# A change to a kernel

A Trainium2 kernel in raw Bass. Each change is traced through the code before it is run; then its result is given, and at the end why.

## The inputs

From the reference program:

~~~python
kernel_name = 'mk_gps_d1_gnn_r8_1a441d'
~~~

The reference program's inputs, by name, type and shape:

~~~text
x: float32 [6250, 256]
src: int32 [100000]
dst: int32 [100000]
L0_gnn_weight: float32 [256, 256]
L0_gnn_attn_l: float32 [4, 64]
L0_gnn_attn_r: float32 [4, 64]
L0_mix_w_qkv: float32 [1536, 256]
L0_mix_w_out: float32 [256, 512]
L0_mix_b_out: float32 [256]
L0_ffn_router_w1: float32 [256, 128]
L0_ffn_router_b1: float32 [128]
L0_ffn_router_w2: float32 [128, 6]
L0_ffn_router_b2: float32 [6]
L0_ffn_expert_w1: float32 [6, 256, 256]
L0_ffn_expert_b1: float32 [6, 256]
L0_ffn_expert_w2: float32 [6, 256, 256]
L0_ffn_expert_b2: float32 [6, 256]
L0_ffn_expert_w3: float32 [6, 256, 256]
L0_ffn_expert_b3: float32 [6, 256]
~~~

## The kernel

This version passes the check below. Parts that the changes do not touch are left out, as marked.

~~~python
import concourse.bass as bass
from concourse import mybir
from contextlib import ExitStack
FP32 = mybir.dt.float32
FP32R = mybir.dt.float32r
I32 = mybir.dt.int32
ALU = mybir.AluOpType
ACT = mybir.ActivationFunctionType
AX = mybir.AxisListType
N, D = 6250, 256
GH, GC = 4, 64
MH, MC = 8, 64
MI = MH * MC
E, F, RH = 6, 256, 128
EPS = 1e-5
P = 125
T = N // P
KC = D // 128
CH = 5
CHUNKS = T // CH
XB = 4
PR = T // 2
KB, VB, LAG = 4, 3, 3
XTW = D + GH
GW = D + 2 * GH
SQ = MC + 1
Q = 10
SIZES = (4, 5, 5, 4, 4, 3)
ENDS = tuple(sum(SIZES[:g + 1]) for g in range(len(SIZES)))
GROUPS = len(SIZES)
RB = 4
SLOTS = 5
S = 128
HB = 2
REG = N + S
EP = 8
NT = (N + E * (S - 1)) // S
PAIRS = NT // HB
U = 7
U1 = 5
EL = 3
ROW = D + 6
C_NMR, C_R, C_W, C_TOK, C_POS = D, D + 1, D + 2, D + 4, D + 5
ROW1 = D + ROW
SKIP = 1 << 20
LW = KC * F
EW = 3 * LW
ROUNDS = 3 * E
AL_STEPS, R_STEPS = 6, 20
ROUTE_STEPS = (0, 1, 9, 14)
ROUTE = {end - 1: g for g, end in enumerate(ENDS)}
STATS_AT = {c: max(0, -(-(CH * c - 7) // 2)) for c in range(2, CHUNKS)}
PREP_EPS, PREP_BO, PREP_W = 1, 15, 20
POOL_C = 14
def group_of(i):
    return next(g for g in range(GROUPS) if i < ENDS[g])
def tiles_of(g):
    return range(2 * (ENDS[g] - SIZES[g]), 2 * ENDS[g])
def gps_layer(nc, x, src, dst, w_kv, w_q, w_oT, b_out, w_g, a_l, a_r, rw1, rb1, rw2, rb2,
              ew1, eb1, ew2, eb2, ew3, eb3, out):
    ctx = ExitStack()
    with ctx:
        def sb(name, shape, dt=FP32):
            return ctx.enter_context(nc.sbuf_tensor(name, shape, dt))
        def sem(name):
            return ctx.enter_context(nc.semaphore(name))
        def placed(name, shape, dt=FP32):
            at = -(-nc.sbuf_base // 32) * 32
            return sb(name, shape, dt), at
        def over(name, shape, at, dt=FP32):
            return nc.alloc_sbuf_tensor_at(name, shape, dt, offset=at)[:, :]
        xt_tab = nc.dram_tensor("xt_tab", (N, XTW), FP32, kind="Internal").ap()
        al_tab = nc.dram_tensor("al_tab", (N, GH), FP32, kind="Internal").ap()
        tab0 = nc.dram_tensor("tab0", (E * REG + S, ROW), FP32, kind="Internal").ap()
        tab1 = nc.dram_tensor("tab1", (E * REG + S, ROW1), FP32, kind="Internal").ap()
        wt_h = nc.dram_tensor("wt_h", (E, 128, EW), FP32, kind="Internal").ap()
        wt_l = nc.dram_tensor("wt_l", (E, 128, EW), FP32, kind="Internal").ap()
# ... lines 78 to 93 left out
        skip_rows = sb("skip_rows", [128, ROW1])
# ... lines 95 to 97 left out
        work = sb("work", [128, 6 * MI])
# ... lines 99 to 156 left out
        NTT = NT
        NM = -(-N // S)
# ... lines 159 to 170 left out
        tab_row = sb("tab_row", [1, 2, NTT], I32)
        tab_e = sb("tab_e", [1, 2, NTT], I32)
        fill = sb("fill", [1, 2, EP], I32)
        rb = [(arena, weight_in)[u >= U1][:, at:at + HB * ROW1].rearrange("p (b n) -> p b n", b=HB)
              for u in range(U) for at in (u % U1 * HB * ROW1,)]
        WT = HB * KC * S
        xe = staged[:, 0:2 * HB * D].rearrange("p (a b n) -> p a b n", a=2, b=HB)
        def halves(rows, at):
            return rows[:, at:at + WT].rearrange("p (b c n) -> p b c n", b=HB, c=KC)
        def rows_of(rows, at):
            return rows[:, at:at + HB * F].rearrange("p (b n) -> p b n", b=HB)
        hs1, hs2 = rows_of(work, 0), rows_of(work, HB * F)
        b3w = [rows_of(work, HB * F * (2 + b)) for b in range(2)]
        b3_sb = xring[:, 0:E * D]
# ... lines 185 to 187 left out
        in_h, h1_h, h2_h = [halves(now_h, WT * i) for i in range(3)]
        in_l, h1_l, h2_l = [halves(now_l, WT * i) for i in range(3)]
        be = [over(f"be{q}", [128, E * F], at) for q, at in enumerate((wkv_h_at, wkv_l_at))]
        kv_ps = [ctx.enter_context(nc.psum_tensor(f"kv_ps{b}", [128, 2 * MI], FP32)) for b in range(2)]
        pt = [ctx.enter_context(nc.psum_tensor(f"pt{b}", [128, 512], FP32)) for b in range(2)]
        xt_ps = ctx.enter_context(nc.psum_tensor("xt_ps", [128, 512], FP32))
        d_ps = ctx.enter_context(nc.psum_tensor("d_ps", [128, 512], FP32))
        def quad(bank):
            return bank[:, 0:WT].rearrange("p (b c n) -> p b c n", b=HB, c=KC)
        def two_rows(bank):
            return bank[:, 0:HB * F].rearrange("p (b n) -> p b n", b=HB)
# ... lines 199 to 204 left out
        tin_ps, th1_ps, th2_ps = quad(pt[0]), quad(pt[1]), quad(xt_ps)
        l1_ps, l2_ps = two_rows(banks[0]), two_rows(banks[1])
        l3_ps = [two_rows(banks[2 + b]) for b in range(2)]
# ... lines 208 to 236 left out
        cnt_done, tstep, tab_done, fill_out = sem("cnt_done"), sem("tstep"), sem("tab_done"), [sem(f"fill_out{k}") for k in range(2)]
        fill_ready = sem("fill_ready")
        r_in = [sem(f"r_in{u}") for u in range(U)]
        xe_done, tin_done, in_h_done, in_l_done = sem("xe_done"), sem("tin_done"), sem("in_h_done"), sem("in_l_done")
        l1_done, hs1_done, th1_done = sem("l1_done"), sem("hs1_done"), sem("th1_done")
        h1_h_done, h1_l_done = sem("h1_h_done"), sem("h1_l_done")
        l2_done, hs2_done, th2_done = sem("l2_done"), sem("hs2_done"), sem("th2_done")
        h2_h_done, h2_l_done = sem("h2_h_done"), sem("h2_l_done")
        l3_done, y_done, b3w_ready, b3w_done = sem("l3_done"), sem("y_done"), sem("b3w_ready"), sem("b3w_done")
        z_out = [sem(f"z_out{u}") for u in range(U)]
# ... lines 247 to 250 left out
        STORE = 16 * 3
        WIDE = (slice(0, 112), slice(112, P))
        def loaded(c):
            return x_in[c % XB], 32 * (c // XB + 1)
        def cv_tile(r):
            return 2 + 5 * r // 2
        def scattered(g):
            return 16 * sum(2 * SIZES[a] for a in range(g % RB, g + 1, RB))
        def experts(engine, regs, k, j):
            part = regs[(j // EL) % 2]
            engine.load(part, tab_e[0:1, k, j * HB:(j + EL) * HB])
            return [engine.snap(reg, min_val=0, max_val=E - 1) for reg in part]
        def expert_regs(engine, name):
            return [[engine.alloc_register(f"{name}{h}_{i}") for i in range(EL * HB)] for h in range(2)]
        def tiles(engine, k, regs, step):
            es = {}
            for j in range(-1, PAIRS + 2):
                if has(j) and j % EL == 0:
                    for i, e in enumerate(experts(engine, regs, k, j)):
                        es[j + i // HB, i % HB] = e
                step(j, es)
        def turn(n):
            return n // U
        def uses(u, n):
            return (n - u + U - 1) // U
        def has(j):
            return 0 <= j < PAIRS
        block = ctx.enter_context(nc.Block())
        @block.sync
        def _(sp):
            def chunks(w):
                return w.rearrange("(c p) n -> p c n", p=128)
            def wide(to, frm, signal):
                for part in WIDE:
                    sp.dma_start(to[part], frm[part]).then_inc(signal, 16)
            def put(r):
                e, at = r // 3, (r % 3) * LW
                for tab, half in ((wt_h, cv_h[r % 2].bitcast(FP32)), (wt_l, cv_l[r % 2])):
                    sp.dma_start(tab[e, :, at:at + LW], half).then_inc(cv_out[r % 2], 16)
            def take(r):
                sp.dma_start(cv_raw[r % 2].rearrange("p (c n) -> p c n", c=KC),
                             (ew1, ew2, ew3)[r % 3][r // 3].rearrange("(c p) n -> p c n", p=128)).then_inc(raw_in[r % 2], 16)
            def load_x(c):
                wide(xc[c % XB], x_t[:, c * CH:(c + 1) * CH, :], x_in[c % XB])
# ... lines 295 to 331 left out
            def load_x2(i):
                wide(x2in[:, i % SLOTS, :, :], x_t[:, 2 * i:2 * i + 2, :], x2_in[i % SLOTS])
# ... lines 334 to 337 left out
            for layer, b in enumerate((eb1, eb2)):
                sp.dma_start(be[layer], b.rearrange("e n -> (e n)").partition_broadcast(128)).then_inc(be_in, 16)
            for b in range(2):
                sp.wait_ge(cv_out[b], 16 * ROUNDS)
            for i in range(PR):
# ... lines 343 to 345 left out
                if i % 3 == 2 and i // 3 < E:
                    e = i // 3
                    sp.wait_ge(ma_done, i + 1)
                    for new, tab in ((we_h, wt_h), (we_l, wt_l)):
                        sp.dma_start(new[:, e * EW:(e + 1) * EW].bitcast(FP32), tab[e]).then_inc(we_in, 16)
            sp.wait_ge(y2_done, PR)
            sp.dma_start(b3_sb, eb3.rearrange("e n -> (e n)").partition_broadcast(128)).then_inc(b3_in, 16)
            sp.wait_ge(pool_c, POOL_C)
            for k in range(2):
                tab = (tab0, tab1)[k]
                sp.dma_start(tab[E * REG:E * REG + S, :], skip_rows[:, ROW1 - tab.shape[1]:ROW1]).then_inc(fill_out[k], 16)
            sp.wait_ge(fill_ready, 1)
            end_regs = [sp.alloc_register(f"end{e}") for e in range(E)]
            def fill_up(k):
                tab = (tab0, tab1)[k]
                rows = skip_rows[:, ROW1 - tab.shape[1]:ROW1]
                sp.load(end_regs, fill[0:1, k, 0:E])
                for reg in end_regs:
                    end = sp.snap(reg, min_val=0, max_val=(E - 1) * REG + N)
                    sp.dma_start(tab[bass.ds(end, S), :], rows).then_inc(fill_out[k], 16)
            fill_up(0)
            sp.wait_ge(tab_done, 1)
            sp.wait_ge(fill_out[0], 16 * (E + 1))
            for g in range(GROUPS - RB, GROUPS):
                sp.wait_ge(sc_out[g % RB], scattered(g))
            def load(k, j):
                tab = (tab0, tab1)[k]
                n = k * PAIRS + j
                for h in range(HB):
                    first = sp.value_load(tab_row[0:1, k, j * HB + h:j * HB + h + 1], min_val=0, max_val=E * REG)
                    if h == 0 and turn(n) > 0:
                        sp.wait_ge(z_out[n % U], turn(n) * 16 * HB)
                    sp.dma_start(rb[n % U][:, h, ROW1 - tab.shape[1]:ROW1], tab[bass.ds(first, S), :]).then_inc(r_in[n % U], 16)
            for k in range(2):
                if k == 1:
                    sp.wait_ge(tab_done, 2)
                    for u in range(U):
                        sp.wait_ge(z_out[u], 16 * HB * uses(u, PAIRS))
                    sp.wait_ge(fill_out[1], 16 * (E + 1))
                for j in range(PAIRS):
                    load(k, j)
                    if k == 0 and j == U - 1:
                        fill_up(1)
            for u in range(U):
                sp.wait_ge(z_out[u], 16 * HB * uses(u, 2 * PAIRS))
        @block.gpsimd
        def _(pool):
# ... lines 393 to 396 left out
            for old in (x_h, x_l):
                pool.memset(old[:, :, :, P:128].bitcast(FP32), 0.0).then_inc(pool_c, 1)
            def normal(t):
                c = t // CH
                if t % CH == 0:
                    pool.wait_ge(fin_done, 2 * c + 2)
                if t >= 4:
                    pool.wait_ge(pt_ready, t - 3)
                at = c % 2 * CH + t % CH
                pool.tensor_scalar(xn[:, t % 4, :], xc[c % XB][:, t % CH, :], rs[:, at:at + 1], nmr[:, at:at + 1],
                                   ALU.mult, ALU.add).then_inc(xn_ready, 1)
            def kv_lower(part):
                half, c = part // 2, part % 2
                cols = slice(half * MI, half * MI + MI)
                pool.wait_ge(kv_hd, half + 1)
                pool.tensor_tensor(wkv_l[:, c, cols], kv_raw[:, c, cols], wkv_h[:, c, cols].bitcast(FP32),
                                   ALU.subtract).then_inc(kv_ld, 1)
            for t in range(T):
                normal(t)
# ... lines 416 to 444 left out
            pool.iota(jj[:, :], pattern=[[1, NTT]], base=0, channel_multiplier=0,
                      allow_small_or_imprecise_dtypes=True).then_inc(pool_c, 1)
            pool.memset(skip_rows[:, 0:D + C_TOK], 0.0).then_inc(pool_c, 1)
            pool.iota(skip_rows[:, D + C_TOK:ROW1].bitcast(I32), pattern=[[0, 2]], base=SKIP,
                      channel_multiplier=0).then_inc(pool_c, 1)
            for g in range(GROUPS):
                pool.wait_ge(row_ready, g + 1)
                for j in range(2 * SIZES[g]):
                    pool.indirect_dma_start(out=tab0, out_offset=bass.IndirectOffsetOnAxis(ap=pos0[:, g % RB, j:j + 1], axis=0),
                                            in_=xr[g % RB][:, j, :], in_offset=None).then_inc(sc_out[g % RB], 16)
            for k in range(2):
                def third_bias(j):
                    n = k * PAIRS + j
                    for h in range(HB):
                        row = rb[n % U][:, h, :]
                        pool.wait_ge(b3w_ready, n * HB + h + 1)
                        pool.tensor_tensor(row[:, 0:D], b3w[n % 2][:, h, :], row[:, D:2 * D] if k == 0 else row[:, 0:D],
                                           ALU.add).then_inc(b3w_done, 1)
                def scatter(j):
                    u = (k * PAIRS + j) % U
                    for h in range(HB):
                        pool.wait_ge(y_done, (k * PAIRS + j) * HB + h + 1)
                        if k == 0:
                            pool.indirect_dma_start(
                                out=tab1, out_offset=bass.IndirectOffsetOnAxis(
                                    ap=rb[u][:, h, D + C_POS:D + C_POS + 1].bitcast(I32), axis=0),
                                in_=rb[u][:, h, :], in_offset=None, bounds_check=E * REG - 1, oob_is_err=False
                            ).then_inc(z_out[u], 16)
                        else:
                            pool.indirect_dma_start(
                                out=out, out_offset=bass.IndirectOffsetOnAxis(
                                    ap=rb[u][:, h, D + C_TOK:D + C_TOK + 1].bitcast(I32), axis=0),
                                in_=rb[u][:, h, 0:D], in_offset=None, bounds_check=N - 1, oob_is_err=False
                            ).then_inc(z_out[u], 16)
                for j in range(PAIRS + 2):
                    if has(j):
                        third_bias(j)
                    if has(j - 2):
                        scatter(j - 2)
        @block.scalar
        def _(act):
            def stdev(c):
                part = slice(c % 2 * CH, c % 2 * CH + CH)
                act.wait_ge(ag_done, (c + 1) * CH)
                act.activation(sd[:, part], mv[:, part, 1], ACT.Sqrt, bias=eps_sb[0:P, 0:1]).then_inc(sd_done, 1)
            def upper(i):
                act.wait_ge(pt_ready, 2 * i + 2)
                act.activation(x_h[:, 2 * i:2 * i + 2, :, 0:P], quad(pt[i % 2])[:, :, :, 0:P], ACT.Copy).then_inc(xh_ready, 1)
            def table(t):
                act.wait_ge(xt_ready, t + 1)
                if t % CH == 0 and t >= 2 * CH:
                    act.wait_ge(xt_out[t // CH % 2], STORE * (t // CH // 2))
                act.activation(xts[:, t % (2 * CH), :], banks[t % 4][0:P, 0:GW], ACT.Copy).then_inc(xts_done, 1)
            act.wait_ge(prep, PREP_EPS)
            stdev(0)
            act.wait_ge(wg_c, 1)
            act.activation(wg_h[:, :, :], wg_raw, ACT.Copy).then_inc(wg_hd, 1)
            upper(0)
            stdev(1)
# ... lines 504 to 521 left out
            def exps():
                act.activation(al[:, 2, :, :], al[:, 1, :, :], ACT.Exp).then_inc(ex_done, 1)
# ... lines 524 to 553 left out
            def step(i):
                if 0 <= i - 2 < PR:
                    act.wait_ge(rh_done, i - 1)
                    act.activation(rhT[:, :], rh_ps[:, 0:2 * P], ACT.Relu, bias=rb1_sb[:, 0:1]).then_inc(rhT_done, 1)
                if i < PR:
                    part = slice(i % 2 * 2, i % 2 * 2 + 2)
                    act.wait_ge(ag2_done, 2 * i + 2)
                    act.activation(sd[:, part], mv[:, part, 1], ACT.Sqrt, bias=eps_sb[0:P, 0:1]).then_inc(sd2_done, 1)
                if 0 <= i - 1 < PR:
                    g, q = group_of(i - 1), (i - 1) % 2
                    act.wait_ge(fin2_done, 2 * i)
                    if i >= 3:
                        act.wait_ge(t2_done, i - 2)
                    for h in range(2):
                        row = xr[g % RB][:, 2 * (i - 1) + h - tiles_of(g)[0], :]
                        act.activation(xnr[:, q, h, :], row[:, 0:D], ACT.Identity, bias=row[:, C_NMR:C_NMR + 1],
                                       scale=row[:, C_R:C_R + 1]).then_inc(xn2_done, 1)
                    act.wait_ge(t2_done, i)
                    act.activation(xTr[:, :, :, 0:P], quad(pt[q])[:, :, :, 0:P], ACT.Copy).then_inc(xT2_done, 1)
                if i - 2 in ROUTE:
                    b = ROUTE[i - 2]
                    n = 2 * SIZES[b]
                    act.wait_ge(lgx_ready, b + 1)
                    act.activation(lg[:, 2, 0:n, :], lg[:, 1, 0:n, :], ACT.Exp).then_inc(ex2_done, 1)
                if i - 4 in ROUTE:
                    b = ROUTE[i - 4]
                    n = 2 * SIZES[b]
                    act.wait_ge(d_ready, b + 1)
                    act.activation(tw[:, 5, 0:n], tw[:, 4, 0:n], ACT.Exp).then_inc(ex3_done, 1)
            for i in range(PR + 6):
                step(i)
            act.wait_ge(tab_done, 2)
            act_e = expert_regs(act, "act_e")
            act.wait_ge(b3_in, 16)
            for k in range(2):
                def normal(j):
                    n = k * PAIRS + j
                    act.wait_ge(r_in[n % U], 16 * HB * (turn(n) + 1))
                    for h in range(HB):
                        row = rb[n % U][:, h, :]
                        act.activation(xe[:, j % 2, h, :], row[:, D:2 * D], ACT.Identity,
                                       bias=row[:, D + C_NMR:D + C_NMR + 1],
                                       scale=row[:, D + C_R:D + C_R + 1]).then_inc(xe_done, 1)
                def third_bias(j, es):
                    n = k * PAIRS + j
                    if n >= 2:
                        act.wait_ge(b3w_done, (n - 1) * HB)
                    for h in range(HB):
                        w = D + C_W + k
                        act.activation(b3w[n % 2][:, h, :], b3_sb[:, bass.ds(es[j, h] * D, D)], ACT.Copy,
                                       scale=rb[n % U][:, h, w:w + 1]).then_inc(b3w_ready, 1)
                def step(j, es):
                    done = k * PAIRS + j + 1
                    if has(j + 1):
                        act.wait_ge(tin_done, done + 1)
                        act.activation(in_h, tin_ps, ACT.Copy).then_inc(in_h_done, 1)
                    if has(j + 2):
                        normal(j + 2)
                    if has(j):
                        act.wait_ge(th1_done, done)
                        act.activation(h1_h, th1_ps, ACT.Relu).then_inc(h1_h_done, 1)
                    if has(j - 1):
                        act.wait_ge(th2_done, done - 1)
                        act.activation(h2_h, th2_ps, ACT.Relu).then_inc(h2_h_done, 1)
                    if has(j):
                        third_bias(j, es)
                normal(0)
                tiles(act, k, act_e, step)
        @block.vector
        def _(dve):
            done = [0]
            def link(ins):
                done[0] += 1
                ins.then_inc(prep, 1)
                dve.wait_ge(prep, done[0])
            def bc(ap, n):
                return ap.unsqueeze(len(ap.shape)).to_broadcast([*ap.shape, n])
            def stats(tt):
# ... lines 632 to 643 left out
            def finish(c):
# ... lines 645 to 649 left out
                dve.wait_ge(fin_done, 2 * c + 1)
                dve.scalar_tensor_tensor(nmr[:, part], mv[:, part, 0], -1.0, rs[:, part], ALU.mult, ALU.mult).then_inc(fin_done, 1)
            def lower(i):
                dve.wait_ge(xh_ready, i + 1)
# ... lines 654 to 747 left out
            def lower_cv(r):
                dve.wait_ge(cvh_done, r + 1)
                dve.tensor_tensor(cv_l[r % 2], cv_raw[r % 2], cv_h[r % 2].bitcast(FP32), ALU.subtract).then_inc(cvl_done, 1)
# ... lines 751 to 884 left out
            tlink(dve.tensor_tensor(cnt[:, :, :], ends_ps, ebase[0:1, :, :], ALU.subtract))
            dve.tensor_copy(fill[:, :, :], ends_ps).then_inc(fill_ready, 1)
            ce = cnt[:, :, :].rearrange("p k e -> p (k e)")
            nc_v = ncmp.rearrange("p k e m -> p (k e) m")
# ... lines 889 to 893 left out
            for k in range(2):
# ... lines 895 to 904 left out
                tlink(dve.tensor_copy(tab_row[:, k, :], tf[:, 6, k, :]))
                dve.tensor_copy(tab_e[:, k, :], tf[:, 7, k, :]).then_inc(tab_done, 1)
            dve.wait_ge(tab_done, 2)
            dve_e = expert_regs(dve, "dve_e")
            dve.wait_ge(be_in, 32)
            for k in range(2):
                def plus_bias(rows, outp, layer, j, es, finished):
                    for h in range(HB):
                        dve.tensor_tensor(rows[:, h, :], outp[:, h, :], be[layer][:, bass.ds(es[j, h] * F, F)], ALU.add).then_inc(finished, 1)
                def plus_rows(j):
                    n = k * PAIRS + j
                    dve.wait_ge(l3_done, n + 1)
                    dve.wait_ge(b3w_done, (n + 1) * HB)
                    for h in range(HB):
                        row, w = rb[n % U][:, h, :], D + C_W + k
                        dve.scalar_tensor_tensor(row[:, 0:D], l3_ps[n % 2][:, h, :], row[:, w:w + 1], row[:, 0:D],
                                                 ALU.mult, ALU.add).then_inc(y_done, 1)
                def step(j, es):
                    done = k * PAIRS + j + 1
                    if has(j):
                        dve.wait_ge(l1_done, done)
                        plus_bias(hs1, l1_ps, 0, j, es, hs1_done)
                    if has(j + 1):
                        dve.wait_ge(in_h_done, done + 1)
                        dve.tensor_tensor(in_l, tin_ps, in_h.bitcast(FP32), ALU.subtract).then_inc(in_l_done, 1)
                    if has(j - 1):
                        dve.wait_ge(l2_done, done - 1)
                        plus_bias(hs2, l2_ps, 1, j - 1, es, hs2_done)
                    if has(j):
                        dve.wait_ge(h1_h_done, done)
                        dve.scalar_tensor_tensor(h1_l, th1_ps, 0.0, h1_h.bitcast(FP32), ALU.max, ALU.subtract).then_inc(h1_l_done, 1)
                    if has(j - 2):
                        plus_rows(j - 2)
                    if has(j - 1):
                        dve.wait_ge(h2_h_done, done - 1)
                        dve.scalar_tensor_tensor(h2_l, th2_ps, 0.0, h2_h.bitcast(FP32), ALU.max, ALU.subtract).then_inc(h2_l_done, 1)
                tiles(dve, k, dve_e, step)
        @block.tensor
        def _(pe):
            pe.wait_ge(pool_c, 4)
            def turn_in(i):
                for h in range(2):
# ... lines 947 to 951 left out
                    last.then_inc(pt_ready, 1)
            def product(outp, t, w_h, w_l):
                for c in range(KC):
                    pe.matmul(outp, x_h[:, t, c, :], w_h(c), start=c == 0, stop=False)
# ... lines 956 to 1069 left out
            pe.wait_ge(we_in, 32 * E)
            pe.wait_ge(tab_done, 2)
            pe_e = expert_regs(pe, "pe_e")
            def turned(outp, rows):
                for h in range(HB):
                    for c in range(KC):
                        last = pe.transpose(outp[:, h, c, :], rows[:, h, c * 128:(c + 1) * 128], ident[:, :])
                return last
            def expert_layer(outp, layer, hi, lo, e):
                at = e * EW + layer * LW
                for c in range(KC):
                    w = bass.ds(at + c * F, F)
                    pe.matmul(outp, hi[:, c, :], we_h[:, w], start=c == 0, stop=False)
                    pe.matmul(outp, hi[:, c, :], we_l[:, w], start=False, stop=False)
                    last = pe.matmul(outp, lo[:, c, :], we_h[:, w], start=False, stop=c == KC - 1)
                return last
            for k in range(2):
                def step(j, es):
                    done = k * PAIRS + j + 1
                    if has(j):
                        pe.wait_ge(in_l_done, done)
                        for h in range(HB):
                            last = expert_layer(l1_ps[:, h, :], 0, in_h[:, h, :, :], in_l[:, h, :, :], es[j, h])
                        last.then_inc(l1_done, 1)
                    if has(j + 1):
                        pe.wait_ge(xe_done, (done + 1) * HB)
                        turned(tin_ps, xe[:, (j + 1) % 2, :, :]).then_inc(tin_done, 1)
                    if has(j - 1):
                        pe.wait_ge(h1_l_done, done - 1)
                        for h in range(HB):
                            last = expert_layer(l2_ps[:, h, :], 1, h1_h[:, h, :, :], h1_l[:, h, :, :], es[j - 1, h])
                        last.then_inc(l2_done, 1)
                    if has(j):
                        pe.wait_ge(hs1_done, done * HB)
                        turned(th1_ps, hs1).then_inc(th1_done, 1)
                    if has(j - 2):
                        n = done - 3
                        pe.wait_ge(h2_l_done, n + 1)
                        if n >= 2:
                            pe.wait_ge(y_done, (n - 1) * HB)
                        for h in range(HB):
                            last = expert_layer(l3_ps[n % 2][:, h, :], 2, h2_h[:, h, :, :], h2_l[:, h, :, :], es[j - 2, h])
                        last.then_inc(l3_done, 1)
                    if has(j - 1):
                        pe.wait_ge(hs2_done, (done - 1) * HB)
                        turned(th2_ps, hs2).then_inc(th2_done, 1)
                tiles(pe, k, pe_e, step)
def kernel(**inputs):
    import numpy as np
    import concourse.bacc as bacc
    from concourse.bass_utils import run_bass_kernel_spmd as run
    wqkv = np.asarray(inputs["L0_mix_w_qkv"])
    given = {
        "x": inputs["x"], "src": inputs["src"], "dst": inputs["dst"],
        "w_kv": wqkv[MI:].T, "w_q": wqkv[:MI], "w_oT": np.asarray(inputs["L0_mix_w_out"]).T,
        "b_out": inputs["L0_mix_b_out"], "w_g": inputs["L0_gnn_weight"],
        "a_l": inputs["L0_gnn_attn_l"], "a_r": inputs["L0_gnn_attn_r"],
        "rw1": inputs["L0_ffn_router_w1"], "rb1": inputs["L0_ffn_router_b1"],
        "rw2": inputs["L0_ffn_router_w2"], "rb2": inputs["L0_ffn_router_b2"],
        "ew1": inputs["L0_ffn_expert_w1"], "eb1": inputs["L0_ffn_expert_b1"],
        "ew2": inputs["L0_ffn_expert_w2"], "eb2": inputs["L0_ffn_expert_b2"],
        "ew3": inputs["L0_ffn_expert_w3"], "eb3": inputs["L0_ffn_expert_b3"],
    }
    nc = bacc.Bacc("TRN2", target_bir_lowering=False, num_devices=1)
    arrays, aps = {}, []
    for name, a in given.items():
        a = np.ascontiguousarray(a)
        arrays[f"in_{name}"] = a
        aps.append(nc.dram_tensor(f"in_{name}", a.shape, mybir.dt.from_np(a.dtype), kind="ExternalInput").ap())
    out = nc.dram_tensor("out_x", (N, D), FP32, kind="ExternalOutput").ap()
    gps_layer(nc, *aps, out)
    r = run(nc, [arrays], core_ids=[0])
    return r.results[0]["out_x"]
~~~

## The check

Each version is built for the chip and then run in the instruction-level simulator with its race detector on. The run must end, and the outputs must be finite and agree with the reference within bounds. A version can fail by a data race, a semaphore race, a deadlock, NaN or inf, wrong values, a read of memory that it has not written, or a refusal by the build. The simulator fills memory that was never written with NaN and refuses most reads of bytes that still belong to an earlier tile.

## Change 1, to the kernel above

~~~diff
--- before.py
+++ after.py
@@ -42,6 +42,9 @@
 ROW = D + 6
 C_NMR, C_R, C_W, C_TOK, C_POS = D, D + 1, D + 2, D + 4, D + 5
 ROW1 = D + ROW
+ALL = 2 * PAIRS
+AHEAD = 5
+YB = 4
 SKIP = 1 << 20
 LW = KC * F
 EW = 3 * LW
@@ -72,7 +75,8 @@
         xt_tab = nc.dram_tensor("xt_tab", (N, XTW), FP32, kind="Internal").ap()
         al_tab = nc.dram_tensor("al_tab", (N, GH), FP32, kind="Internal").ap()
         tab0 = nc.dram_tensor("tab0", (E * REG + S, ROW), FP32, kind="Internal").ap()
-        tab1 = nc.dram_tensor("tab1", (E * REG + S, ROW1), FP32, kind="Internal").ap()
+        tab1 = nc.dram_tensor("tab1", (E * REG + S, ROW), FP32, kind="Internal").ap()
+        half = nc.dram_tensor("half", (E * REG + S, D), FP32, kind="Internal").ap()
         wt_h = nc.dram_tensor("wt_h", (E, 128, EW), FP32, kind="Internal").ap()
         wt_l = nc.dram_tensor("wt_l", (E, 128, EW), FP32, kind="Internal").ap()
         ident = sb("ident", [128, 128])
@@ -180,7 +184,7 @@
         def rows_of(rows, at):
             return rows[:, at:at + HB * F].rearrange("p (b n) -> p b n", b=HB)
         hs1, hs2 = rows_of(work, 0), rows_of(work, HB * F)
-        b3w = [rows_of(work, HB * F * (2 + b)) for b in range(2)]
+        yw = [rows_of(work, HB * F * (2 + b)) for b in range(YB)]
         b3_sb = xring[:, 0:E * D]
         we_h, we_l = over("we_h", [128, E * EW], x_h_at, FP32R), over("we_l", [128, E * EW], x_l_at, FP32R)
         now_h, now_l = [over(f"now_{q}", [128, 3 * WT], at + 4 * E * EW, FP32R)
@@ -235,14 +239,14 @@
         sc_out = [sem(f"sc_out{b}") for b in range(RB)]
         we_in, be_in, b3_in = sem("we_in"), sem("be_in"), sem("b3_in")
         cnt_done, tstep, tab_done, fill_out = sem("cnt_done"), sem("tstep"), sem("tab_done"), [sem(f"fill_out{k}") for k in range(2)]
-        fill_ready = sem("fill_ready")
-        r_in = [sem(f"r_in{u}") for u in range(U)]
+        fill_ready, second_out = sem("fill_ready"), sem("second_out")
+        r_in, p_in = [sem(f"r_in{u}") for u in range(U)], [sem(f"p_in{u}") for u in range(U)]
         xe_done, tin_done, in_h_done, in_l_done = sem("xe_done"), sem("tin_done"), sem("in_h_done"), sem("in_l_done")
         l1_done, hs1_done, th1_done = sem("l1_done"), sem("hs1_done"), sem("th1_done")
         h1_h_done, h1_l_done = sem("h1_h_done"), sem("h1_l_done")
         l2_done, hs2_done, th2_done = sem("l2_done"), sem("hs2_done"), sem("th2_done")
         h2_h_done, h2_l_done = sem("h2_h_done"), sem("h2_l_done")
-        l3_done, y_done, b3w_ready, b3w_done = sem("l3_done"), sem("y_done"), sem("b3w_ready"), sem("b3w_done")
+        l3_done, y_done, b3w_ready, xb_done, sum_done = sem("l3_done"), sem("y_done"), sem("b3w_ready"), sem("xb_done"), sem("sum_done")
         z_out = [sem(f"z_out{u}") for u in range(U)]
         x_t = x.rearrange("(p t) n -> p t n", t=T)
         xt_t = xt_tab.rearrange("(p t) n -> p t n", t=T)
@@ -256,25 +260,29 @@
             return 2 + 5 * r // 2
         def scattered(g):
             return 16 * sum(2 * SIZES[a] for a in range(g % RB, g + 1, RB))
-        def experts(engine, regs, k, j):
-            part = regs[(j // EL) % 2]
+        def experts(engine, regs, n):
+            k, j = n // PAIRS, n % PAIRS
+            part = regs[(n // EL) % 2]
             engine.load(part, tab_e[0:1, k, j * HB:(j + EL) * HB])
             return [engine.snap(reg, min_val=0, max_val=E - 1) for reg in part]
         def expert_regs(engine, name):
             return [[engine.alloc_register(f"{name}{h}_{i}") for i in range(EL * HB)] for h in range(2)]
-        def tiles(engine, k, regs, step):
+        def tiles(engine, regs, step):
             es = {}
-            for j in range(-1, PAIRS + 2):
-                if has(j) and j % EL == 0:
-                    for i, e in enumerate(experts(engine, regs, k, j)):
-                        es[j + i // HB, i % HB] = e
-                step(j, es)
+            for n in range(-1, ALL + 2):
+                if has(n) and n % EL == 0:
+                    for i, e in enumerate(experts(engine, regs, n)):
+                        es[n + i // HB, i % HB] = e
+                step(n, es)
         def turn(n):
             return n // U
-        def uses(u, n):
-            return (n - u + U - 1) // U
-        def has(j):
-            return 0 <= j < PAIRS
+        def has(n):
+            return 0 <= n < ALL
+        def halves_in(n):
+            return len(range(n % U + -(-(PAIRS - n % U) // U) * U, n + 1, U))
+        def emptied(n):
+            u = n % U
+            return z_out[u], 16 * sum(2 * HB if m < PAIRS else HB for m in range(u, n + 1, U))
         block = ctx.enter_context(nc.Block())
         @block.sync
         def _(sp):
@@ -353,12 +361,12 @@
             sp.wait_ge(pool_c, POOL_C)
             for k in range(2):
                 tab = (tab0, tab1)[k]
-                sp.dma_start(tab[E * REG:E * REG + S, :], skip_rows[:, ROW1 - tab.shape[1]:ROW1]).then_inc(fill_out[k], 16)
+                sp.dma_start(tab[E * REG:E * REG + S, :], skip_rows[:, D:ROW1]).then_inc(fill_out[k], 16)
             sp.wait_ge(fill_ready, 1)
             end_regs = [sp.alloc_register(f"end{e}") for e in range(E)]
             def fill_up(k):
                 tab = (tab0, tab1)[k]
-                rows = skip_rows[:, ROW1 - tab.shape[1]:ROW1]
+                rows = skip_rows[:, D:ROW1]
                 sp.load(end_regs, fill[0:1, k, 0:E])
                 for reg in end_regs:
                     end = sp.snap(reg, min_val=0, max_val=(E - 1) * REG + N)
@@ -368,26 +376,36 @@
             sp.wait_ge(fill_out[0], 16 * (E + 1))
             for g in range(GROUPS - RB, GROUPS):
                 sp.wait_ge(sc_out[g % RB], scattered(g))
-            def load(k, j):
-                tab = (tab0, tab1)[k]
-                n = k * PAIRS + j
+            def load_rows(n):
+                k, j = n // PAIRS, n % PAIRS
                 for h in range(HB):
                     first = sp.value_load(tab_row[0:1, k, j * HB + h:j * HB + h + 1], min_val=0, max_val=E * REG)
-                    if h == 0 and turn(n) > 0:
-                        sp.wait_ge(z_out[n % U], turn(n) * 16 * HB)
-                    sp.dma_start(rb[n % U][:, h, ROW1 - tab.shape[1]:ROW1], tab[bass.ds(first, S), :]).then_inc(r_in[n % U], 16)
-            for k in range(2):
-                if k == 1:
-                    sp.wait_ge(tab_done, 2)
-                    for u in range(U):
-                        sp.wait_ge(z_out[u], 16 * HB * uses(u, PAIRS))
-                    sp.wait_ge(fill_out[1], 16 * (E + 1))
-                for j in range(PAIRS):
-                    load(k, j)
-                    if k == 0 and j == U - 1:
-                        fill_up(1)
-            for u in range(U):
-                sp.wait_ge(z_out[u], 16 * HB * uses(u, 2 * PAIRS))
+                    if h == 0 and n >= U:
+                        sp.wait_ge(*emptied(n - U))
+                    if h == 0 and n == PAIRS:
+                        sp.wait_ge(tab_done, 2)
+                        sp.wait_ge(fill_out[1], 16 * (E + 1))
+                        sp.wait_ge(second_out, 16 * HB * PAIRS)
+                    sp.dma_start(rb[n % U][:, h, D:ROW1], (tab0, tab1)[k][bass.ds(first, S), :]).then_inc(r_in[n % U], 16)
+            def load_half(n):
+                for h in range(HB):
+                    j = (n - PAIRS) * HB + h
+                    first = sp.value_load(tab_row[0:1, 1, j:j + 1], min_val=0, max_val=E * REG)
+                    sp.dma_start(rb[n % U][:, h, 0:D], half[bass.ds(first, S), :]).then_inc(p_in[n % U], 16)
+            late = PAIRS
+            for n in range(ALL):
+                load_rows(n)
+                if n == U - 1:
+                    fill_up(1)
+                if n >= PAIRS + U - 1:
+                    while late < min(n - 3, ALL):
+                        load_half(late)
+                        late += 1
+            while late < ALL:
+                load_half(late)
+                late += 1
+            for n in range(ALL - U, ALL):
+                sp.wait_ge(*emptied(n))
         @block.gpsimd
         def _(pool):
             pool.memset(ident[:, :], 0.0).then_inc(pool_c, 1)
@@ -452,35 +470,55 @@
                 for j in range(2 * SIZES[g]):
                     pool.indirect_dma_start(out=tab0, out_offset=bass.IndirectOffsetOnAxis(ap=pos0[:, g % RB, j:j + 1], axis=0),
                                             in_=xr[g % RB][:, j, :], in_offset=None).then_inc(sc_out[g % RB], 16)
-            for k in range(2):
-                def third_bias(j):
-                    n = k * PAIRS + j
-                    for h in range(HB):
-                        row = rb[n % U][:, h, :]
-                        pool.wait_ge(b3w_ready, n * HB + h + 1)
-                        pool.tensor_tensor(row[:, 0:D], b3w[n % 2][:, h, :], row[:, D:2 * D] if k == 0 else row[:, 0:D],
-                                           ALU.add).then_inc(b3w_done, 1)
-                def scatter(j):
-                    u = (k * PAIRS + j) % U
-                    for h in range(HB):
-                        pool.wait_ge(y_done, (k * PAIRS + j) * HB + h + 1)
-                        if k == 0:
-                            pool.indirect_dma_start(
-                                out=tab1, out_offset=bass.IndirectOffsetOnAxis(
-                                    ap=rb[u][:, h, D + C_POS:D + C_POS + 1].bitcast(I32), axis=0),
-                                in_=rb[u][:, h, :], in_offset=None, bounds_check=E * REG - 1, oob_is_err=False
-                            ).then_inc(z_out[u], 16)
-                        else:
-                            pool.indirect_dma_start(
-                                out=out, out_offset=bass.IndirectOffsetOnAxis(
-                                    ap=rb[u][:, h, D + C_TOK:D + C_TOK + 1].bitcast(I32), axis=0),
-                                in_=rb[u][:, h, 0:D], in_offset=None, bounds_check=N - 1, oob_is_err=False
-                            ).then_inc(z_out[u], 16)
-                for j in range(PAIRS + 2):
-                    if has(j):
-                        third_bias(j)
-                    if has(j - 2):
-                        scatter(j - 2)
+            def second_rows(n):
+                u = n % U
+                pool.wait_ge(r_in[u], 16 * HB * (turn(n) + 1))
+                for h in range(HB):
+                    pool.indirect_dma_start(
+                        out=tab1, out_offset=bass.IndirectOffsetOnAxis(
+                            ap=rb[u][:, h, D + C_POS:D + C_POS + 1].bitcast(I32), axis=0),
+                        in_=rb[u][:, h, D:ROW1], in_offset=None, bounds_check=E * REG - 1, oob_is_err=False
+                    ).then_inc(second_out, 16)
+            def put_half(n):
+                u = n % U
+                for h in range(HB):
+                    pool.wait_ge(y_done, n * HB + h + 1)
+                    pool.indirect_dma_start(
+                        out=half, out_offset=bass.IndirectOffsetOnAxis(
+                            ap=rb[u][:, h, D + C_POS:D + C_POS + 1].bitcast(I32), axis=0),
+                        in_=yw[n % YB][:, h, :], in_offset=None, bounds_check=E * REG - 1, oob_is_err=False
+                    ).then_inc(z_out[u], 16)
+            def residual(n):
+                pool.wait_ge(r_in[n % U], 16 * HB * (turn(n) + 1))
+                for h in range(HB):
+                    pool.wait_ge(b3w_ready, n * HB + h + 1)
+                    pool.tensor_tensor(yw[n % YB][:, h, :], yw[n % YB][:, h, :], rb[n % U][:, h, D:2 * D],
+                                       ALU.add).then_inc(xb_done, 1)
+            def put_rows(n):
+                u = n % U
+                pool.wait_ge(p_in[u], 16 * HB * halves_in(n))
+                for h in range(HB):
+                    row = rb[u][:, h, :]
+                    at = (n - PAIRS) * HB + h + 1
+                    pool.wait_ge(y_done, n * HB + h + 1)
+                    pool.tensor_tensor(row[:, 0:D], yw[n % YB][:, h, :], row[:, 0:D], ALU.add).then_inc(sum_done, 1)
+                    pool.wait_ge(sum_done, at)
+                    pool.indirect_dma_start(
+                        out=out, out_offset=bass.IndirectOffsetOnAxis(
+                            ap=row[:, D + C_TOK:D + C_TOK + 1].bitcast(I32), axis=0),
+                        in_=row[:, 0:D], in_offset=None, bounds_check=N - 1, oob_is_err=False
+                    ).then_inc(z_out[u], 16)
+            for n in range(AHEAD):
+                second_rows(n)
+            for n in range(PAIRS):
+                put_half(n)
+                if n + AHEAD < PAIRS:
+                    second_rows(n + AHEAD)
+            residual(PAIRS)
+            for n in range(PAIRS, ALL):
+                if n + 1 < ALL:
+                    residual(n + 1)
+                put_rows(n)
         @block.scalar
         def _(act):
             def stdev(c):
@@ -585,40 +623,40 @@
             act.wait_ge(tab_done, 2)
             act_e = expert_regs(act, "act_e")
             act.wait_ge(b3_in, 16)
-            for k in range(2):
-                def normal(j):
-                    n = k * PAIRS + j
-                    act.wait_ge(r_in[n % U], 16 * HB * (turn(n) + 1))
-                    for h in range(HB):
-                        row = rb[n % U][:, h, :]
-                        act.activation(xe[:, j % 2, h, :], row[:, D:2 * D], ACT.Identity,
-                                       bias=row[:, D + C_NMR:D + C_NMR + 1],
-                                       scale=row[:, D + C_R:D + C_R + 1]).then_inc(xe_done, 1)
-                def third_bias(j, es):
-                    n = k * PAIRS + j
-                    if n >= 2:
-                        act.wait_ge(b3w_done, (n - 1) * HB)
-                    for h in range(HB):
-                        w = D + C_W + k
-                        act.activation(b3w[n % 2][:, h, :], b3_sb[:, bass.ds(es[j, h] * D, D)], ACT.Copy,
-                                       scale=rb[n % U][:, h, w:w + 1]).then_inc(b3w_ready, 1)
-                def step(j, es):
-                    done = k * PAIRS + j + 1
-                    if has(j + 1):
-                        act.wait_ge(tin_done, done + 1)
-                        act.activation(in_h, tin_ps, ACT.Copy).then_inc(in_h_done, 1)
-                    if has(j + 2):
-                        normal(j + 2)
-                    if has(j):
-                        act.wait_ge(th1_done, done)
-                        act.activation(h1_h, th1_ps, ACT.Relu).then_inc(h1_h_done, 1)
-                    if has(j - 1):
-                        act.wait_ge(th2_done, done - 1)
-                        act.activation(h2_h, th2_ps, ACT.Relu).then_inc(h2_h_done, 1)
-                    if has(j):
-                        third_bias(j, es)
-                normal(0)
-                tiles(act, k, act_e, step)
+            def normal(n):
+                act.wait_ge(r_in[n % U], 16 * HB * (turn(n) + 1))
+                for h in range(HB):
+                    row = rb[n % U][:, h, :]
+                    act.activation(xe[:, n % 2, h, :], row[:, D:2 * D], ACT.Identity,
+                                   bias=row[:, D + C_NMR:D + C_NMR + 1],
+                                   scale=row[:, D + C_R:D + C_R + 1]).then_inc(xe_done, 1)
+            def third_bias(n, es):
+                if n >= YB:
+                    old = n - YB
+                    if old < PAIRS:
+                        act.wait_ge(*emptied(old))
+                    else:
+                        act.wait_ge(sum_done, (old - PAIRS + 1) * HB)
+                for h in range(HB):
+                    w = D + C_W + n // PAIRS
+                    act.activation(yw[n % YB][:, h, :], b3_sb[:, bass.ds(es[n, h] * D, D)], ACT.Copy,
+                                   scale=rb[n % U][:, h, w:w + 1]).then_inc(b3w_ready, 1)
+            def step(n, es):
+                if has(n + 1):
+                    act.wait_ge(tin_done, n + 2)
+                    act.activation(in_h, tin_ps, ACT.Copy).then_inc(in_h_done, 1)
+                if has(n + 2):
+                    normal(n + 2)
+                if has(n):
+                    act.wait_ge(th1_done, n + 1)
+                    act.activation(h1_h, th1_ps, ACT.Relu).then_inc(h1_h_done, 1)
+                if has(n - 1):
+                    act.wait_ge(th2_done, n)
+                    act.activation(h2_h, th2_ps, ACT.Relu).then_inc(h2_h_done, 1)
+                if has(n):
+                    third_bias(n, es)
+            normal(0)
+            tiles(act, act_e, step)
         @block.vector
         def _(dve):
             done = [0]
@@ -907,38 +945,38 @@
             dve.wait_ge(tab_done, 2)
             dve_e = expert_regs(dve, "dve_e")
             dve.wait_ge(be_in, 32)
-            for k in range(2):
-                def plus_bias(rows, outp, layer, j, es, finished):
-                    for h in range(HB):
-                        dve.tensor_tensor(rows[:, h, :], outp[:, h, :], be[layer][:, bass.ds(es[j, h] * F, F)], ALU.add).then_inc(finished, 1)
-                def plus_rows(j):
-                    n = k * PAIRS + j
-                    dve.wait_ge(l3_done, n + 1)
-                    dve.wait_ge(b3w_done, (n + 1) * HB)
-                    for h in range(HB):
-                        row, w = rb[n % U][:, h, :], D + C_W + k
-                        dve.scalar_tensor_tensor(row[:, 0:D], l3_ps[n % 2][:, h, :], row[:, w:w + 1], row[:, 0:D],
-                                                 ALU.mult, ALU.add).then_inc(y_done, 1)
-                def step(j, es):
-                    done = k * PAIRS + j + 1
-                    if has(j):
-                        dve.wait_ge(l1_done, done)
-                        plus_bias(hs1, l1_ps, 0, j, es, hs1_done)
-                    if has(j + 1):
-                        dve.wait_ge(in_h_done, done + 1)
-                        dve.tensor_tensor(in_l, tin_ps, in_h.bitcast(FP32), ALU.subtract).then_inc(in_l_done, 1)
-                    if has(j - 1):
-                        dve.wait_ge(l2_done, done - 1)
-                        plus_bias(hs2, l2_ps, 1, j - 1, es, hs2_done)
-                    if has(j):
-                        dve.wait_ge(h1_h_done, done)
-                        dve.scalar_tensor_tensor(h1_l, th1_ps, 0.0, h1_h.bitcast(FP32), ALU.max, ALU.subtract).then_inc(h1_l_done, 1)
-                    if has(j - 2):
-                        plus_rows(j - 2)
-                    if has(j - 1):
-                        dve.wait_ge(h2_h_done, done - 1)
-                        dve.scalar_tensor_tensor(h2_l, th2_ps, 0.0, h2_h.bitcast(FP32), ALU.max, ALU.subtract).then_inc(h2_l_done, 1)
-                tiles(dve, k, dve_e, step)
+            def plus_bias(rows, outp, layer, n, es, finished):
+                for h in range(HB):
+                    dve.tensor_tensor(rows[:, h, :], outp[:, h, :], be[layer][:, bass.ds(es[n, h] * F, F)], ALU.add).then_inc(finished, 1)
+            def weighted(n):
+                dve.wait_ge(l3_done, n + 1)
+                if n < PAIRS:
+                    dve.wait_ge(b3w_ready, (n + 1) * HB)
+                else:
+                    dve.wait_ge(xb_done, (n - PAIRS + 1) * HB)
+                for h in range(HB):
+                    w = D + C_W + n // PAIRS
+                    dve.scalar_tensor_tensor(yw[n % YB][:, h, :], l3_ps[n % 2][:, h, :], rb[n % U][:, h, w:w + 1], yw[n % YB][:, h, :],
+                                             ALU.mult, ALU.add).then_inc(y_done, 1)
+            def step(n, es):
+                if has(n):
+                    dve.wait_ge(l1_done, n + 1)
+                    plus_bias(hs1, l1_ps, 0, n, es, hs1_done)
+                if has(n + 1):
+                    dve.wait_ge(in_h_done, n + 2)
+                    dve.tensor_tensor(in_l, tin_ps, in_h.bitcast(FP32), ALU.subtract).then_inc(in_l_done, 1)
+                if has(n - 1):
+                    dve.wait_ge(l2_done, n)
+                    plus_bias(hs2, l2_ps, 1, n - 1, es, hs2_done)
+                if has(n):
+                    dve.wait_ge(h1_h_done, n + 1)
+                    dve.scalar_tensor_tensor(h1_l, th1_ps, 0.0, h1_h.bitcast(FP32), ALU.max, ALU.subtract).then_inc(h1_l_done, 1)
+                if has(n - 2):
+                    weighted(n - 2)
+                if has(n - 1):
+                    dve.wait_ge(h2_h_done, n)
+                    dve.scalar_tensor_tensor(h2_l, th2_ps, 0.0, h2_h.bitcast(FP32), ALU.max, ALU.subtract).then_inc(h2_l_done, 1)
+            tiles(dve, dve_e, step)
         @block.tensor
         def _(pe):
             pe.wait_ge(pool_c, 4)
@@ -1083,37 +1121,35 @@
                     pe.matmul(outp, hi[:, c, :], we_l[:, w], start=False, stop=False)
                     last = pe.matmul(outp, lo[:, c, :], we_h[:, w], start=False, stop=c == KC - 1)
                 return last
-            for k in range(2):
-                def step(j, es):
-                    done = k * PAIRS + j + 1
-                    if has(j):
-                        pe.wait_ge(in_l_done, done)
-                        for h in range(HB):
-                            last = expert_layer(l1_ps[:, h, :], 0, in_h[:, h, :, :], in_l[:, h, :, :], es[j, h])
-                        last.then_inc(l1_done, 1)
-                    if has(j + 1):
-                        pe.wait_ge(xe_done, (done + 1) * HB)
-                        turned(tin_ps, xe[:, (j + 1) % 2, :, :]).then_inc(tin_done, 1)
-                    if has(j - 1):
-                        pe.wait_ge(h1_l_done, done - 1)
-                        for h in range(HB):
-                            last = expert_layer(l2_ps[:, h, :], 1, h1_h[:, h, :, :], h1_l[:, h, :, :], es[j - 1, h])
-                        last.then_inc(l2_done, 1)
-                    if has(j):
-                        pe.wait_ge(hs1_done, done * HB)
-                        turned(th1_ps, hs1).then_inc(th1_done, 1)
-                    if has(j - 2):
-                        n = done - 3
-                        pe.wait_ge(h2_l_done, n + 1)
-                        if n >= 2:
-                            pe.wait_ge(y_done, (n - 1) * HB)
-                        for h in range(HB):
-                            last = expert_layer(l3_ps[n % 2][:, h, :], 2, h2_h[:, h, :, :], h2_l[:, h, :, :], es[j - 2, h])
-                        last.then_inc(l3_done, 1)
-                    if has(j - 1):
-                        pe.wait_ge(hs2_done, (done - 1) * HB)
-                        turned(th2_ps, hs2).then_inc(th2_done, 1)
-                tiles(pe, k, pe_e, step)
+            def step(n, es):
+                if has(n):
+                    pe.wait_ge(in_l_done, n + 1)
+                    for h in range(HB):
+                        last = expert_layer(l1_ps[:, h, :], 0, in_h[:, h, :, :], in_l[:, h, :, :], es[n, h])
+                    last.then_inc(l1_done, 1)
+                if has(n + 1):
+                    pe.wait_ge(xe_done, (n + 2) * HB)
+                    turned(tin_ps, xe[:, (n + 1) % 2, :, :]).then_inc(tin_done, 1)
+                if has(n - 1):
+                    pe.wait_ge(h1_l_done, n)
+                    for h in range(HB):
+                        last = expert_layer(l2_ps[:, h, :], 1, h1_h[:, h, :, :], h1_l[:, h, :, :], es[n - 1, h])
+                    last.then_inc(l2_done, 1)
+                if has(n):
+                    pe.wait_ge(hs1_done, (n + 1) * HB)
+                    turned(th1_ps, hs1).then_inc(th1_done, 1)
+                if has(n - 2):
+                    m = n - 2
+                    pe.wait_ge(h2_l_done, m + 1)
+                    if m >= 2:
+                        pe.wait_ge(y_done, (m - 1) * HB)
+                    for h in range(HB):
+                        last = expert_layer(l3_ps[m % 2][:, h, :], 2, h2_h[:, h, :, :], h2_l[:, h, :, :], es[m, h])
+                    last.then_inc(l3_done, 1)
+                if has(n - 1):
+                    pe.wait_ge(hs2_done, n * HB)
+                    turned(th2_ps, hs2).then_inc(th2_done, 1)
+            tiles(pe, pe_e, step)
 def kernel(**inputs):
     import numpy as np
     import concourse.bacc as bacc
~~~

### Trace

1. Hunks in order.
 - Constants: `ALL`, `AHEAD = 5`, `YB = 4`.
 - DRAM: `tab1` narrows from `ROW1` to `ROW` columns; new `half` of `(E * REG + S, D)`.
 - SBUF: `b3w` (2 buffers in `work`) becomes `yw` (4 buffers).
 - Semaphores: `second_out`, `p_in[u]`, `xb_done`, `sum_done` added; `b3w_done` removed.
 - Helpers: `experts`, `tiles`, `has` use a global index n; `uses` goes; `halves_in` and `emptied` arrive.
 - sync: fills use `skip_rows[:, D:ROW1]`; `load_rows`, `load_half` and a final drain by `emptied`.
 - gpsimd: `second_rows`, `put_half`, `residual`, `put_rows`.
 - scalar, vector, tensor: the two k loops merge into one run over n, and `weighted` replaces `plus_rows`.

2. Numbers. `NT = (6250 + 6*127)//128 = 7012//128 = 54`, `HB = 2`, so `PAIRS = 27` and `ALL = 54`. `U = 7`. 27 is a multiple of `EL = 3`, so groups of experts never straddle the two halves. `ROW = 262`, `ROW1 = 518`.

3. `tab1` shape. The fill `skip_rows[:, D:ROW1]` is 518 - 256 = 262 columns, equal to `ROW`. Its last two columns hold `SKIP` as before. `load_rows` writes `rb[..][:, h, D:ROW1]`, 262 columns, and `second_rows` writes the same 262 columns to `tab1`. The shapes agree.

4. `yw`. The last buffer is at `HB * F * (2 + 3) = 2560`, ending at 3072, and `work` has `6 * MI = 3072` columns. It ends exactly at the tile's end. `hs1` and `hs2` hold 0 to 1024 and `yw` starts at 1024, so they are disjoint. The earlier users of `work` are partly in left-out lines. The first `yw` write follows `act.wait_ge(tab_done, 2)`, late in the vector program.

5. Expert registers. At n = 3q the part `q % 2` is reloaded, displacing group q-2, whose last index is 3q-4. The steps read back to n-2 = 3q-2. At n = 27 the group is 9, part 1, after group 8 in part 0. No live value is lost.

6. `tab_row` for k = 1 is read by `value_load` at n = 27 before `sp.wait_ge(tab_done, 2)`. Is that unordered? At n = 26 the sync engine would already have waited on `emptied(19)`. That wait depends on `y_done`, which the vector engine raises after its own `dve.wait_ge(tab_done, 2)`. That chain orders the read, provided `emptied` can be met.

7. `emptied(n)` asks for `16 * sum(2 * HB if m < PAIRS else HB for m in range(u, n + 1, U))` on `z_out[u]`. For n = 0: u = 0, the sum is 4, the wait is 64. For n = 1: `z_out[1]` at 64. For n = 7: `z_out[0]` at 128. So four increments of 16 per first-half pair are expected.

8. Who increments `z_out`? Two places in the new code:
 - `put_half(n)`: per h, one indirect DMA with `.then_inc(z_out[u], 16)`, so 32 per pair.
 - `put_rows(n)`: the same, for n >= 27, so 32 per pair.
 `second_rows(n)` ends in `.then_inc(second_out, 16)` and does not touch `z_out`. The sync engine indeed counts those separately: `sp.wait_ge(second_out, 16 * HB * PAIRS)`, 864 = 27 pairs of 32. So a first-half pair yields 32 on `z_out[u]`, while `emptied` expects 64.

9. Can the missing 32 arrive from elsewhere? The next pair in slot 0 is n = 7. `put_half(7)` would bring `z_out[0]` to 64. It needs `y_done` at 15, which needs layer results for pair 7, which need `r_in[0]` at `16 * HB * 2 = 64` in `normal(7)`. That is raised only by `load_rows(7)`, which stands behind `sp.wait_ge(*emptied(0))`, i.e. `z_out[0] >= 64`. This is a circle. A second circle exists on the scalar engine: `third_bias(4)` has old = 0 < 27 and waits `emptied(0)` = 64 as well.

10. First trips by hand.
 - sync: `load_rows(0)` to `load_rows(6)` go with no `z_out` wait, then `fill_up(1)`, then `load_rows(7)` stops at `z_out[0] >= 64`.
 - gpsimd: `second_rows(0..4)` add 32 each to `second_out`. `put_half(0)` waits `y_done` 1 and 2, and leaves `z_out[0]` = 32. It follows with `second_rows(5)`, then `put_half(1)` and `second_rows(6)`, then `put_half(2)`, after which `second_rows(7)` waits `r_in[0] >= 64` and stops.
 - scalar: step 4 issues `in_h` for 5, `normal(6)`, `h1_h` for 4, `h2_h` for 3, then `third_bias(4)` stops at 64 against 32.
 - vector: step 4 gives `weighted(2)`, and step 5 waits on `in_h_done` 7, which the scalar engine never reaches.
 - tensor: stops in turn on `in_l_done` or `h1_l_done`.
 Every engine of this phase ends blocked, with no increment outstanding that could release one.

11. Is there a race before that point? `second_rows` reads `rb` after `r_in[u]` is complete, alongside other reads. `yw[n % 4]` goes scalar to vector by `b3w_ready`, and vector to gpsimd by `y_done`. The first four buffers need no reuse. `xe[:, n % 2]` is rewritten by `normal(n + 2)` after `tin_done` n+2, which covers the turn of pair n. `fill_up(1)` writes rows from each expert's end in `tab1`, while `second_rows` scatters to positions below that end. Padding carries `SKIP` = 1048576, above `E*REG - 1` = 38267, and is dropped. Their targets are disjoint.

12. `l3_ps[m % 2]` is rewritten for m >= 2 after `pe.wait_ge(y_done, (m - 1) * HB)`. For m = 2 that is 2, which `weighted(0)` gives. This closes for the trips that run.

13. Second half, had it been reached. `load_half` reads `half[bass.ds(first, S), :]`, but `half` is written only by `put_half` at real positions. No fill covers the rows past each expert's end or the `E*REG` tail, where the old `tab1` fill supplied zeros in all columns. The padding rows would be unwritten bytes, NaN in the simulator, read by `load_half`. Their scatter to `out` is dropped by `bounds_check=N - 1`. This is a possible later fault, and it needs n >= 27.

14. Order of `half` for the reads: `load_rows(27..33)` wait `emptied(20..26)`, all seven slots, before the first `load_half`. With correct counts this would order them. With the present counts none is reached.

15. Weighing. The unwritten `half` rows come only in the second half. The count of 64 against 32 on `z_out[0]` is certain on every schedule and is met at pair 7 on sync and pair 4 on scalar. The forecast is a deadlock.

Verdict before the run: it deadlocks (chance of passing: 2 in 100).

### Result

The version deadlocked.

~~~text
DeadlockException: Deadlock detected!
simulate(): machine quiescent with 14 timeline(s) still parked — deadlock:
  Core 0: PL waits for SP, SP waits for PL.
  Core 0: PL is stuck at I-3416 (RegisterMove, just before kernel.py:477): r_in0 (Sem200) is 32 and must be >= 64. SP I-621 (DMACopy, kernel.py:389) would add 16, but comes 1 instruction after I-21378, where SP is stuck; 13 more instructions would add to it.
  Core 0: SP is stuck at I-21378 (FusedRegOps, just before kernel.py:389): z_out0 (Sem233) is 32 and must be >= 64. PL I-3484 (DMACopy, kernel.py:486) would add 16, but comes 37 instructions after I-3416, where PL is stuck; 13 more instructions would add to it.
  Core 0: DVE is stuck at I-8802 (TensorTensor, kernel.py:967): in_h_done (Sem216) is 6 and must be >= 7. ACT I-5366 (Activation, kernel.py:647) would add 1, but comes 4 instructions after I-21683, where ACT is stuck; 47 more instructions would add to it.
  Core 0: ACT is stuck at I-21683 (FusedRegOps, just before kernel.py:642): z_out0 (Sem233) is 32 and must be >= 64. PL I-
~~~

## Trying a fix

Steps 8 to 10 found it. `z_out0` is 32, from `put_half(0)`; SP and ACT need the 64 of `emptied(0)`, while PL needs `r_in0` at 64 in `second_rows(7)`. A repair must count `put_half` alone and guard each slot's `second_rows` reads separately. Step 13's unwritten padding in `half` is filled too.

~~~diff
--- before.py
+++ after.py
@@ -240,5 +240,5 @@
         we_in, be_in, b3_in = sem("we_in"), sem("be_in"), sem("b3_in")
         cnt_done, tstep, tab_done, fill_out = sem("cnt_done"), sem("tstep"), sem("tab_done"), [sem(f"fill_out{k}") for k in range(2)]
-        fill_ready, second_out = sem("fill_ready"), sem("second_out")
+        fill_ready, second_out = sem("fill_ready"), [sem(f"second_out{u}") for u in range(U)]
         r_in, p_in = [sem(f"r_in{u}") for u in range(U)], [sem(f"p_in{u}") for u in range(U)]
         xe_done, tin_done, in_h_done, in_l_done = sem("xe_done"), sem("tin_done"), sem("in_h_done"), sem("in_l_done")
@@ -282,6 +282,5 @@
             return len(range(n % U + -(-(PAIRS - n % U) // U) * U, n + 1, U))
         def emptied(n):
-            u = n % U
-            return z_out[u], 16 * sum(2 * HB if m < PAIRS else HB for m in range(u, n + 1, U))
+            return z_out[n % U], 16 * HB * (turn(n) + 1)
         block = ctx.enter_context(nc.Block())
         @block.sync
@@ -363,4 +362,5 @@
                 tab = (tab0, tab1)[k]
                 sp.dma_start(tab[E * REG:E * REG + S, :], skip_rows[:, D:ROW1]).then_inc(fill_out[k], 16)
+            sp.dma_start(half[E * REG:E * REG + S, :], skip_rows[:, 0:D]).then_inc(fill_out[1], 16)
             sp.wait_ge(fill_ready, 1)
             end_regs = [sp.alloc_register(f"end{e}") for e in range(E)]
@@ -372,4 +372,6 @@
                     end = sp.snap(reg, min_val=0, max_val=(E - 1) * REG + N)
                     sp.dma_start(tab[bass.ds(end, S), :], rows).then_inc(fill_out[k], 16)
+                    if k == 1:
+                        sp.dma_start(half[bass.ds(end, S), :], skip_rows[:, 0:D]).then_inc(fill_out[1], 16)
             fill_up(0)
             sp.wait_ge(tab_done, 1)
@@ -383,8 +385,11 @@
                     if h == 0 and n >= U:
                         sp.wait_ge(*emptied(n - U))
+                    if h == 0 and U <= n < PAIRS:
+                        sp.wait_ge(second_out[n % U], 16 * HB * turn(n))
                     if h == 0 and n == PAIRS:
                         sp.wait_ge(tab_done, 2)
-                        sp.wait_ge(fill_out[1], 16 * (E + 1))
-                        sp.wait_ge(second_out, 16 * HB * PAIRS)
+                        sp.wait_ge(fill_out[1], 16 * 2 * (E + 1))
+                        for u in range(U):
+                            sp.wait_ge(second_out[u], 16 * HB * len(range(u, PAIRS, U)))
                     sp.dma_start(rb[n % U][:, h, D:ROW1], (tab0, tab1)[k][bass.ds(first, S), :]).then_inc(r_in[n % U], 16)
             def load_half(n):
@@ -479,5 +484,5 @@
                             ap=rb[u][:, h, D + C_POS:D + C_POS + 1].bitcast(I32), axis=0),
                         in_=rb[u][:, h, D:ROW1], in_offset=None, bounds_check=E * REG - 1, oob_is_err=False
-                    ).then_inc(second_out, 16)
+                    ).then_inc(second_out[u], 16)
             def put_half(n):
                 u = n % U
~~~

Each pair now adds the 32 to `z_out[u]` that `emptied` counts, so `load_rows(7)` and `third_bias(4)` proceed. Slot reuse also waits for `second_rows` by slot, and at pair 27 every `tab1` write is waited for without needing `put_half(26)`. Padding of `half` becomes zero, with `fill_out[1]` counting 14 fills. The risks are six more semaphores and the second half, which no run has reached; its waits close when traced by hand. Chance of passing: 83 in 100.

The patched version passed the check.

The pass confirms the recounted `emptied`, the per-slot `second_out[u]` waits and, for the first time, the second half; the patched version was not run on a chip. The patch cures the fault and keeps the merged run. The try says that a repair "must" count `put_half` alone, which is too strong: `second_rows` could also add its increments to `z_out[u]`, which would meet the 64 of `emptied`, with the wait on `second_out` at pair 27 rewritten to match (not run). One wait of the patch comes earlier than it is needed: `load_rows(27)` also waits for the fills of `half`, first read by `load_half(27)` after `load_rows(33)`. No run tested the fill of `half` alone, so its need is not proven.

## Why change 1 failed

The deciding rule is counting in the code: a wait must not exceed what reachable instructions add.

Before the change each slot had one indirect DMA for each of the `HB` tiles of a pair, issued after `y_done` and counted on `z_out[u]`, so `turn(n) * 16 * HB` covered both the result's departure and the reuse of the slot. The change split this in two.

Lowering the threshold alone would leave the `second_rows` read of columns `D:ROW1` without a wait on its own count before pair 27. Within one ring a later packet's write comes after an earlier packet's read, but the Trainium skill's DMA page says that nothing orders DMAs across the 16 engines, over which a DMA's packets may be spread. The patch therefore does not lean on the end of `put_half` for that read; the lower threshold alone was not run. One shared `second_out`, waited for only at the count of the pairs up to `n - U`, would not by itself show that read complete, since transfers of later pairs could fill that count.

The second rule is that a row must be written before it is read: `load_half` takes `S` rows from `first`, padding included, while `put_half` writes real positions only. This rests on the code; no run failed on it.

A chip would hang on the same counts (chip not run).

The trace in hindsight. Steps 7 to 9 decided it. The result settles the stopping points of SP, PL, ACT and DVE.

Step 10 is false in "stops in turn on `in_l_done` or `h1_l_done`": by the code the tensor engine passes those and stops in its step 5 on `hs2_done` >= 10, at 8. No message shows that stop.

Step 13 is false in "supplied zeros in all columns": 516 of 518 are zero and the last two hold `SKIP`. Its fault itself stands in the code (not run): the patched version fills those rows before they are read, so its pass neither shows nor refutes that they would have failed.

Step 4 leans on left-out lines for earlier users of `work`.

To carry over. When a change moves some DMAs of a slot to another semaphore, recount per slot what still increments the old one, and compare it with every wait threshold, here `emptied`, before tracing anything later.
